# A change to a kernel

A Trainium2 kernel in raw Bass. Each change is traced through the code before it is run; then its result is given, and at the end why.

## The inputs

From the reference program:

~~~python
kernel_name = 'mk_gnn_preln_d4_gnn_r8_b4bd47'
~~~

The reference program's inputs, by name, type and shape:

~~~text
x: float32 [12500, 64]
src: int32 [200000]
dst: int32 [200000]
edge_attr_32: float32 [200000, 32]
edge_type_9: int32 [200000]
L0_gnn_weights: float32 [3, 18, 64, 64]
L0_gnn_biases: float32 [3, 18, 64]
L1_gnn_W: float32 [768, 64]
L1_gnn_b: float32 [64]
L1_gnn_gamma: float32 [64]
L1_gnn_beta: float32 [64]
L3_gnn_We: float32 [64, 32]
L3_gnn_be: float32 [64]
L3_gnn_W1: float32 [64, 64]
L3_gnn_b1: float32 [64]
L3_gnn_W2: float32 [64, 64]
L3_gnn_b2: float32 [64]
~~~

## The kernel

This version passes the check below. Parts that the changes do not touch are left out, as marked.

~~~python
import concourse.bass as bass
from concourse import mybir
from contextlib import ExitStack
FP32 = mybir.dt.float32
BF16 = mybir.dt.bfloat16
FP16 = mybir.dt.float16
I32 = mybir.dt.int32
ALU = mybir.AluOpType
ACT = mybir.ActivationFunctionType
AX = mybir.AxisListType
P = 128
NODES, F, EDGES, EDGE_F, REL = 12500, 64, 200000, 32, 9
NT = -(-NODES // P)
NPAD = NT * P
LAST = NPAD - 1
TILES = 1568
EPAD = TILES * P
BODY = 16
GRP = 4
PAR = BODY // GRP
ITERS = TILES // BODY
KEYS = NT * REL
KH = KEYS // 2
LANE = 1 << 11
# ... lines 25 to 32 left out
PAD_KEY = 3e38
MID = 6271.5
CH = 7
NCH = NT // CH
REL8 = REL - 1
# ... lines 38 to 44 stand in the diff
def at(i, g):
    return i + g // PAR, g % PAR
def pipeline(eng, *stages):
    depth = len(stages) - 1
    def body(i, first=False, last=False):
# ... lines 50 to 57 left out
    body(0, first=True)
# ... lines 59 to 67 left out
def build(nc, x3, srcL, dstL, dstprev, typeL, attrT, w0, w1, b1r, gam, bet,
          weT, g1T, g1b, g2T, out):
    ctx = ExitStack()
    with ctx:
# ... lines 72 to 74 left out
        def unique(name):
            names[name] = names.get(name, 0) + 1
            return f"{name}_{names[name]}"
        def sem(name):
            return ctx.enter_context(nc.semaphore(name))
        def sems(name, n):
            return [sem(f"{name}{i}") for i in range(n)]
        bank = [ctx.enter_context(nc.psum_tensor(f"bank{i}", [P, 512], FP32)) for i in range(8)]
        htab = [nc.dram_tensor(f"htab{i}", [NPAD, F], FP32).ap() for i in range(3)]
# ... lines 84 to 86 left out
        dst_blocks, src_blocks = (nc.dram_tensor(f"{o}_blocks", [N_BLK, ROW], FP32).ap() for o in ("dst", "src"))
        XF = sb("X", [P, NT * F])
        X = XF[:, :].rearrange("p (a f) -> p a f", f=F)
        HY = sb("HY", [P, 2 * NT * F])
        H = HY[:, 0:NT * F].rearrange("p (a f) -> p a f", f=F)
        Y = HY[:, NT * F:2 * NT * F].rearrange("p (a f) -> p a f", f=F)
        Z = sb("Z", [P, NT * F])
        SQ = Z[:, 0:NT * F].rearrange("p (a f) -> p a f", f=F)
        by_dst, by_src = (
            {"row": sb(f"row_{o}", [P, TILES + BODY], I32), "gate": sb(f"gate_{o}", [P, TILES], BF16),
             "same": sb(f"same_{o}", [P, 1]), "chain": sb(f"chain_{o}", [P, 1]),
             "first_end": sb(f"first_end_{o}", [P, 1], I32)} for o in ("dst", "src"))
        gate_max = sb("gate_max", [P, TILES], BF16)
        same_max, chain_max = sb("same_max", [P, 1]), sb("chain_max", [P, 1])
        lane_base = sb("lane_base", [P, 1])
        lane_sign = sb("lane_sign", [P, 2 * 7])
        ident = sb("ident", [P, P])
        ident_b = sb("ident_b", [P, P], BF16)
        ones = sb("ones", [P, P])
# ... lines 106 to 110 left out
        eps_c = sb("eps_c", [P, 1])
        zero_c = sb("zero_c", [P, 1])
        C = sb("C", [P, NT, 2 * REL])
        col = {n: sb("col_" + n, [P, NT]) for n in
               ("cnt", "deg", "rcnt", "has", "neghas", "rdeg", "amp", "att", "t0", "t1", "mean", "rstd",
                "has_out")}
        end_i = sb("end_i", [P, NT + 2 * CH], I32)
        out_end_i = sb("out_end_i", [P, NT + 2 * CH], I32)
        key_buf = [Z[:, k * LANE:k * LANE + LANE] for k in range(2)]
# ... lines 120 to 140 left out
        with ExitStack() as st:
            def tmp(name, shape, dt=FP32):
                return st.enter_context(nc.sbuf_tensor(unique(name), shape, dt))
# ... lines 144 to 155 left out
            with nc.Block() as block:
                @block.sync
                def _(sp):
                    sp.dma_start(src_i, srcL).then_inc(ldi, 16)
                    sp.dma_start(dst_i, dstL).then_inc(ldi, 16)
                    sp.dma_start(type_i, typeL).then_inc(ldi, 16)
                    sp.dma_start(dstprev_i[:, :], dstprev).then_inc(ldi, 16)
# ... lines 163 to 165 left out
                    def step(ins):
                        ins.then_inc(cst, 1)
                        n[0] += 1
                        pool.wait_ge(cst, n[0])
# ... lines 170 to 198 left out
                def _(dve):
                    n = [0]
                    def step(ins):
                        ins.then_inc(prep, 1)
                        n[0] += 1
# ... lines 204 to 235 left out
                    seen()
# ... lines 237 to 245 stand in the diff
            run = sem("run")
            srt, swap_asked, swapped = sem("so_step"), sem("so_ask"), sem("so_swapped")
            heads_hot, weighed, blk_pe, blocks_out, blocks_found = (
                sem("heads_hot"), sem("weighed"), sem("blk_pe"), sem("blocks_out"), sem("blocks_found"))
            dst_in, dst_kept, dst_read, dst_done = sem("dst_in"), sem("dst_kept"), sem("dst_read"), sem("dst_done")
            blk_in, blk_read, pre_kept, keys_in = (
                sems("blk_in", 2), sem("blk_read"), sem("pre_kept"), sem("keys_in"))
# ... lines 253 to 292 left out
            last = tmp("last", [P, 1], I32)
# ... lines 294 to 300 stand in the diff
                def step(ins):
                    ins.then_inc(srt, 1)
                    n[0] += 1
                def seen():
                    dve.wait_ge(srt, n[0])
                def halves(t, w):
                    v = t.rearrange("p (m u w) -> p m u w", u=2, w=w)
                    return v[:, :, 0, :], v[:, :, 1, :]
                def exchange(outs, ins):
                    seen()
                    step(dve.tensor_tensor(outs[0], ins[0], ins[1], ALU.min))
                    step(dve.tensor_tensor(outs[1], ins[0], ins[1], ALU.max))
                    at[0] ^= 1
                def distance(w):
                    a = at[0]
                    exchange(halves(key_buf[1 - a], w), halves(key_buf[a], w))
                def pairs():
# ... lines 318 to 328 stand in the diff
                    step(dve.tensor_tensor(dst[:, :, 0], lo, hi[:, :, ::-1, :], ALU.min))
                    step(dve.tensor_tensor(dst[:, :, 1], lo[:, :, ::-1, :], hi, ALU.max))
                    at[0] ^= 1
                def flip(k):
                    a = at[0]
                    seen()
                    step(dve.tensor_scalar(key_buf[1 - a], key_buf[a], sign[k], None, ALU.mult))
                    at[0] ^= 1
# ... lines 337 to 341 left out
                def quadrants(bit):
# ... lines 343 to 348 left out
                    step(dve.scalar_tensor_tensor(key_buf[a], key_buf[1 - a], -1.0, key_buf[a], ALU.mult,
                                                  ALU.min))
                def within_lane():
# ... lines 352 to 365 stand in the diff
                step(dve.tensor_tensor(dst[:, 0::2], src[:, 0::2], src[:, 1::2][:, ::-1], ALU.min))
                step(dve.tensor_tensor(dst[:, 1::2], src[:, 0::2][:, ::-1], src[:, 1::2], ALU.max))
# ... lines 368 to 407 left out
            def wide(c, h):
                return col[c][:, h].unsqueeze(2).broadcast_to([P, NT // 2, F])
            def center(dve, step, k):
                h = halves_of_nodes[k]
                step(dve.tensor_reduce(col["t0"][:, h], X[:, h, :], AX.X, ALU.add))
                step(dve.tensor_scalar(col["mean"][:, h], col["t0"][:, h], 1.0 / F, None, ALU.mult))
                step(dve.tensor_tensor(H[:, h, :], X[:, h, :], wide("mean", h), ALU.subtract))
            def spread(dve, step, k):
                dve.wait_ge(ln_a, k + 1)
                step(dve.tensor_reduce(col["t0"][:, halves_of_nodes[k]], SQ[:, halves_of_nodes[k], :], AX.X, ALU.add))
# ... lines 418 to 421 left out
                step(dve.scalar_tensor_tensor(H[:, h, :], H[:, h, :], 0.0, wide("rstd", h), ALU.max, ALU.mult))
# ... lines 423 to 469 left out
                    def step(ins):
                        ins.then_inc(run, 1)
                        n[0] += 1
                        return n[0]
# ... lines 474 to 727 left out
            def tmp(name, shape, dt=FP32):
                return st.enter_context(nc.sbuf_tensor(unique(name), shape, dt))
# ... lines 730 to 736 left out
                    def step(ins):
                        ins.then_inc(nd, 1)
                        nn[0] += 1
                        dve.wait_ge(nd, nn[0])
# ... lines 741 to 767 left out
                    step(dve.tensor_scalar(ta[:, :], col["t0"][:, :], 1e-12, None, ALU.max))
# ... lines 769 to 787 left out
                def _(act):
                    act.wait_ge(nd, 6)
                    act.activation(col["t0"][:, :], col["deg"][:, :], ACT.Ln, bias=1.0).then_inc(nd_act, 1)
# ... lines 791 to 800 left out
        def norm(i, table):
# ... lines 802 to 804 left out
            def wide(c, h):
                return col[c][:, h].unsqueeze(2).broadcast_to([P, NT // 2, F])
            with nc.Block() as block:
                @block.vector
                def _(dve):
                    def step(ins):
                        ins.then_inc(v, 1)
                        n[0] += 1
                        dve.wait_ge(v, n[0])
                    for h in parts:
                        step(dve.tensor_reduce(col["t0"][:, h], X[:, h, :], AX.X, ALU.add))
                        step(dve.tensor_scalar(col["mean"][:, h], col["t0"][:, h], 1.0 / F, None, ALU.mult))
                        step(dve.tensor_tensor(H[:, h, :], X[:, h, :], wide("mean", h), ALU.subtract))
                    for k, h in enumerate(parts):
                        dve.wait_ge(a, a0 + k + 1)
                        step(dve.tensor_reduce(col["t0"][:, h], SQ[:, h, :], AX.X, ALU.add))
                    for k, h in enumerate(parts):
                        dve.wait_ge(a, a0 + k + 3)
# ... lines 823 to 830 stand in the diff
                        act.wait_ge(v, v0 + 3 * k + 3)
                        act.activation(SQ[:, h, :], H[:, h, :], ACT.Square).then_inc(a, 1)
                    for k, h in enumerate(parts):
                        act.wait_ge(v, v0 + 7 + k)
                        act.activation(col["t1"][:, h], col["t0"][:, h], ACT.Sqrt, bias=eps_c[:, :],
                                       scale=1.0 / F).then_inc(a, 1)
# ... lines 837 to 845 left out
        def relational():
# ... lines 847 to 851 left out
            with ExitStack() as st:
                def tmp(name, shape, dt=FP32):
                    return st.enter_context(nc.sbuf_tensor(unique(name), shape, dt))
# ... lines 855 to 877 left out
                with nc.Block() as block:
# ... lines 879 to 955 left out
                    def _(dve):
# ... lines 957 to 1002 left out
                            both(i * 2 + 2, 0)
# ... lines 1004 to 1013 stand in the diff
# ... lines 1014 to 1016 left out
                parts = 2 if with_max else 1
                with nc.Block() as block:
                    @block.tensor
                    def _(pe):
                        for q in range(parts):
                            pe.transpose(bank[0][0:sums, q * P:q * P + P], last[:, q * P:q * P + sums], ident[:, :])
                        for q, gate in enumerate((order["chain"], chain_max)[:parts]):
                            mm = pe.matmul(bank[1][:, q * P:q * P + P], gate[:, :].broadcast_to([P, P]), ident[:, :],
# ... lines 1025 to 1051 stand in the diff
                    @block.gpsimd
                    def _(pool):
# ... lines 1054 to 1117 stand in the diff
                        pipeline(dve, runs)
                    @block.sync
                    def _(sp):
                        def store(i, g):
                            n, b = i * PAR + g, g % 2
                            sp.wait_ge(sum_done, n * GRP + GRP + 1)
# ... lines 1124 to 1128 left out
                        for b in range(2):
                            sp.wait_ge(sent[b], ITERS * PAR // 2 * 16)
                carry_over(r1, 4 * F, Wo[:, 1, GRP - 1, :], by_dst, with_max=True)
        def pna_nodes(table):
            RING = 4
            wl, fetched = sem("pn_wl"), sems("pn_fetched", RING)
            mean_done, ms_done, var_done, std_done = (
# ... lines 1136 to 1156 stand in the diff
                R = tmp("R", [P, RING, CH, 4 * F])
# ... lines 1158 to 1160 left out
                bias = tmp("bias", [P, F])
# ... lines 1162 to 1168 stand in the diff
                var = tmp("var", [P, F])
                fac = tmp("fac", [P, F])
                fac2 = tmp("fac2", [P, F])
# ... lines 1172 to 1179 stand in the diff
                        sp.dma_start(W[:, :, :], w1).then_inc(wl, 16)
                        sp.dma_start(bias[:, :], b1r).then_inc(wl, 16)
                        sp.dma_start(gamma[:, :], gam).then_inc(wl, 16)
                        sp.dma_start(beta[:, :], bet).then_inc(wl, 16)
# ... lines 1184 to 1190 stand in the diff
                    def _(pool):
                        for c in range(NCH):
                            wait(pool, t_done, (c - RING + 1) * CH)
                            for k in range(CH):
                                m = c * CH + k
# ... lines 1196 to 1201 stand in the diff
                        def step(ins):
                            ins.then_inc(bn, 1)
                            n[0] += 1
                            dve.wait_ge(bn, n[0])
                        def means(c):
                            q = c % RING
                            dve.wait_ge(fetched[q], (c // RING + 1) * (CH * 16))
                            dve.tensor_tensor(R[:, q, :, 0:P], R[:, q, :, 0:P],
                                              col["rdeg"][:, nodes(c)].unsqueeze(2).broadcast_to([P, CH, P]), ALU.mult
                                              ).then_inc(mean_done, 1)
# ... lines 1212 to 1218 left out
                        def linear(m, first, end):
# ... lines 1220 to 1232 left out
                            if first <= k < end:
                                dve.wait_ge(y_2, k + 1)
# ... lines 1235 to 1240 stand in the diff
                                                   ALU.add))
                            dve.wait_ge(bn_pe, 1)
                            step(dve.tensor_scalar(mu[:, :], bank[4][:, 0:F], -1.0 / SHIFT_OF, None, ALU.mult))
                            step(dve.tensor_tensor(bias[:, :], bias[:, :], mu[:, :], ALU.add))
                            dve.tensor_tensor(Y[:, nodes(0), :], Y[:, nodes(0), :],
# ... lines 1246 to 1251 stand in the diff
                        means(0)
                        variance(0)
                        for m in range(CH + 2):
# ... lines 1255 to 1279 stand in the diff
                        step(dve.reciprocal(fac2[:, :], fac[:, :]))
                        step(dve.tensor_tensor(fac2[:, :], fac2[:, :], gamma[:, :], ALU.mult))
# ... lines 1282 to 1311 stand in the diff
                        pe.wait_ge(wl, 4 * 16)
                        pe.wait_ge(signed, 1)
                        def transpose(m):
# ... lines 1315 to 1317 left out
                            wait(pe, aT_done, m - 1)
# ... lines 1319 to 1321 left out
                        def product(m):
                            pe.wait_ge(aT_done, m + 1)
                            wait(pe, y_read, m - 3)
                            for h in range(2):
# ... lines 1326 to 1361 stand in the diff
                            act.wait_ge(mean_done, c + 1)
                            wait(act, var_done, (c - 1) * 2)
                            act.activation(ms[:, c % 2, :, :], R[:, c % RING, :, 0:F], ACT.Square).then_inc(ms_done, 1)
# ... lines 1365 to 1373 left out
                        def y_squares(c):
# ... lines 1375 to 1377 left out
                            if c == NCH - 1:
                                act.wait_ge(bn, 4)
                            act.activation(SQ[:, nodes(c), :], Y[:, nodes(c), :], ACT.Square).then_inc(squared, 1)
                        squares(0)
                        roots(0)
                        for m in range(NT):
                            evacuate(m)
# ... lines 1385 to 1417 stand in the diff
            with ExitStack() as st:
                def tmp(name, shape, dt=FP32):
                    return st.enter_context(nc.sbuf_tensor(unique(name), shape, dt))
                win = tmp("win", [P, PAR, GRP], I32)
                G = tmp("G", [P, PAR, GRP, F])
# ... lines 1423 to 1473 left out
            def nodes(c):
                return slice(c * CH, c * CH + CH)
            def per_node(name, c):
                return col[name][:, nodes(c)].unsqueeze(2).broadcast_to([P, CH, F])
            with ExitStack() as st:
                def tmp(name, shape, dt=FP32):
                    return st.enter_context(nc.sbuf_tensor(unique(name), shape, dt))
# ... lines 1481 to 1503 left out
                            dve.tensor_reduce(col["t0"][:, nodes(c)], X[:, nodes(c), :], AX.X, ALU.add
                                              ).then_inc(summed, 1)
                            dve.wait_ge(summed, c + 1)
                            dve.tensor_scalar(col["mean"][:, nodes(c)], col["t0"][:, nodes(c)], 1.0 / F, None, ALU.mult
                                              ).then_inc(means, 1)
                            dve.wait_ge(means, c + 1)
                            dve.tensor_tensor(H[:, nodes(c), :], X[:, nodes(c), :], per_node("mean", c), ALU.subtract
                                              ).then_inc(centered, 1)
                            dve.wait_ge(dev_sq, c + 1)
                            dve.tensor_reduce(col["t0"][:, nodes(c)], SQ[:, nodes(c), :], AX.X, ALU.add
                                              ).then_inc(spread_sq, 1)
# ... lines 1515 to 1517 left out
                            dve.scalar_tensor_tensor(H[:, nodes(c), :], H[:, nodes(c), :], 0.0, per_node("rstd", c),
                                                     ALU.max, ALU.mult).then_inc(normed, 1)
# ... lines 1520 to 1528 left out
                    def _(sp):
                        tv = table.rearrange("(p a) f -> p a f", p=P)
                        for c in range(NCH):
                            sp.wait_ge(normed, c + 1)
                            sp.dma_start(tv[:, nodes(c), :], H[:, nodes(c), :]).then_inc(table_in, 16)
                        sp.wait_ge(table_in, NCH * 16)
# ... lines 1535 to 1540 left out
                def tmp(name, shape, dt=FP32):
                    return st.enter_context(nc.sbuf_tensor(unique(name), shape, dt))
# ... lines 1543 to 1575 left out
                    def _(act):
                        def message(i, g):
                            n, b = i * PAR + g, g % 2
                            act.wait_ge(x_done, n + 1)
                            act.activation(D[:, b, :, :], D[:, b, :, :], ACT.Relu).then_inc(d_done, 1)
                        pipeline(act, message)
# ... lines 1582 to 1635 left out
                def tmp(name, shape, dt=FP32):
                    return st.enter_context(nc.sbuf_tensor(unique(name), shape, dt))
# ... lines 1638 to 1647 left out
                    def _(sp):
                        for t, d in ((W1, g1T), (W2, g2T), (b1, g1b)):
                            sp.dma_start(t[:, :], d).then_inc(wl, 16)
                    @block.gpsimd
                    def _(pool):
                        fetch(pool, r3, win, R, win_ready, fetched)
# ... lines 1654 to 1742 left out
            def _(sp):
                sp.dma_start(out, X[:, :, :]).then_inc(stored, 16)
                sp.wait_ge(stored, 16)
# ... lines 1746 to 1753 left out
    dst = np.asarray(dst)
    dst_flat = np.concatenate([dst, np.full(EPAD - EDGES, LAST, dst.dtype)])
    before = np.concatenate([np.full(1, -1, dst.dtype), dst_flat[TILES - 1:-1:TILES]])
# ... lines 1757 to 1761 left out
    def rows(v):
        return np.broadcast_to(np.asarray(v).reshape(1, F), (P, F))
# ... lines 1764 to 1782 left out
~~~

## The check

Each version is built for the chip and then run in the instruction-level simulator with its race detector on. The run must end, and the outputs must be finite and agree with the reference within bounds. A version can fail by a data race, a semaphore race, a deadlock, NaN or inf, wrong values, a read of memory that it has not written, or a refusal by the build. The simulator fills memory that was never written with NaN and refuses most reads of bytes that still belong to an earlier tile.

## Change 1, to the kernel above

~~~diff
--- before.py
+++ after.py
@@ -38,7 +38,7 @@
 AVG_D_LOG = 2.833
 EPS = 1e-5
 BIG = 1e30
-BN_STEPS = 14
+BN_STEPS = 13
 def wait(eng, s, value):
     if not (isinstance(value, int) and value <= 0):
         eng.wait_ge(s, value)
@@ -237,9 +237,14 @@
                     step(dve.tensor_scalar(lane_sign[:, 0:7], bits_i[:, :], -2.0, 1.0, ALU.mult, ALU.add))
                     seen()
                     step(dve.tensor_tensor(lane_sign[:, 8:14], lane_sign[:, 0:6], lane_sign[:, 1:7], ALU.mult))
-                    step(dve.tensor_copy(key_buf[0][:, 0:TILES], key_f))
-                    for t in key_buf:
-                        step(dve.memset(t[:, TILES:LANE], PAD_KEY))
+                    first = key_buf[0].rearrange("p (j t) -> p j t", t=2)
+                    sign = lane_sign[:, 0:1]
+                    half = LANE // 2
+                    step(dve.tensor_scalar(first[:, :, 0], key_f[:, 0:half], sign, None, ALU.mult))
+                    step(dve.tensor_scalar(first[:, 0:TILES - half, 1], key_f[:, half:TILES], sign, None, ALU.mult))
+                    step(dve.tensor_scalar(first[:, TILES - half:half, 1],
+                                           zero_c[:, 0:1].broadcast_to([P, LANE - TILES]), PAD_KEY, sign,
+                                           ALU.add, ALU.mult))
                     split(src_i, ia, ib)
                     step(dve.scalar_tensor_tensor(by_dst["row"][:, 0:TILES], ia, float(NT), ib, ALU.mult, ALU.add))
                     step(dve.tensor_copy(ident_b[:, :], ident[:, :]))
@@ -294,7 +299,7 @@
             last_id = tmp("last_id", [P, 1], I32)
             heads_copied = (24, 53)
             sign = {n: lane_sign[:, n:n + 1] for n in range(14)}
-            swaps, final = ((1, 5), (0, 6), (1, 5)), 0
+            swaps, final = ((0, 5), (1, 6), (0, 5)), 1
             halves_of_nodes = (slice(0, NT // 2), slice(NT // 2, NT))
             def sort_keys(dve):
                 n, at, swap_no = [0], [0], [0]
@@ -318,11 +323,9 @@
                     a = at[0]
                     exchange((key_buf[1 - a][:, 0::2], key_buf[1 - a][:, 1::2]),
                              (key_buf[a][:, 0::2], key_buf[a][:, 1::2]))
-                def filled(t, w):
-                    return t[:, 0:-(-TILES // w) * w]
                 def mirrored(k):
                     a = at[0]
-                    src, dst = (filled(key_buf[q], 4 * k).rearrange("p (m u j t) -> p m u j t", u=2, j=k, t=2)
+                    src, dst = (key_buf[q].rearrange("p (m u j t) -> p m u j t", u=2, j=k, t=2)
                                 for q in (a, 1 - a))
                     lo, hi = src[:, :, 0], src[:, :, 1]
                     seen()
@@ -352,14 +355,10 @@
                     pairs()
                     for b in range(9, -1, -1):
                         distance(2 << b)
-                def filled_distance(w):
-                    a = at[0]
-                    exchange(halves(filled(key_buf[1 - a], 2 * w), w), halves(filled(key_buf[a], 2 * w), w))
                 for b in range(10):
                     mirrored(1 << b)
                     for d in range(b - 1, -1, -1):
-                        filled_distance(2 << d)
-                flip(0)
+                        distance(2 << d)
                 a = at[0]
                 src, dst = key_buf[a], key_buf[1 - a]
                 seen()
@@ -823,8 +822,6 @@
                         step(dve.reciprocal(col["rstd"][:, h], col["t1"][:, h]))
                         step(dve.scalar_tensor_tensor(H[:, h, :], H[:, h, :], 0.0, wide("rstd", h), ALU.max,
                                                       ALU.mult))
-                    for h in parts:
-                        step(dve.tensor_tensor(X[:, h, :], X[:, h, :], H[:, h, :], ALU.add))
                 @block.scalar
                 def _(act):
                     for k, h in enumerate(parts):
@@ -1004,10 +1001,13 @@
                         both(NT // 2 - 2, 1)
                         both(NT // 2 - 1, 0, last=True)
                         add_mean(NT // 2 - 1, 0)
+        CARRY = ("up", "rows", "joined", "run", "down", "fixed", "put")
+        carried = {s: sem(f"co_{s}") for s in CARRY}
+        carry_counts = {s: 0 for s in CARRY}
         def carry_over(table, width, last, order, with_max=False):
             sums = min(width, P)
-            up, rows_in, joined, run, down, fixed, put = (
-                sem(unique(f"co_{s}")) for s in ("up", "rows", "joined", "run", "down", "fixed", "put"))
+            up, rows_in, joined, run, down, fixed, put = (carried[s] for s in CARRY)
+            before = dict(carry_counts)
             with ExitStack() as st:
                 def tmp(name, shape, dt=FP32):
                     return st.enter_context(nc.sbuf_tensor(unique(name), shape, dt))
@@ -1025,27 +1025,27 @@
                                            start=True, stop=True)
                         mm.then_inc(up, 1)
                         for q in range(parts):
-                            pe.wait_ge(run, q + 2)
+                            pe.wait_ge(run, before["run"] + q + 2)
                             pe.transpose(bank[2 + q][:, 0:sums], total[0:sums, q, 0:P], ident[0:sums, 0:sums]
                                          ).then_inc(down, 1)
                     @block.scalar
                     def _(act):
-                        act.wait_ge(up, 1)
+                        act.wait_ge(up, before["up"] + 1)
                         act.activation(lasts[0:sums, 0:parts * P], bank[0][0:sums, 0:parts * P], ACT.Copy
                                        ).then_inc(joined, 1)
                     @block.vector
                     def _(dve):
                         dve.memset(total[:, :, 0:1], 0.0).then_inc(run, 1)
-                        dve.wait_ge(joined, 1)
+                        dve.wait_ge(joined, before["joined"] + 1)
                         for q, (op0, op1) in enumerate(((ALU.mult, ALU.add), (ALU.add, ALU.max))[:parts]):
-                            dve.wait_ge(run, q + 1)
+                            dve.wait_ge(run, before["run"] + q + 1)
                             dve.tensor_tensor_scan(total[0:sums, q, 1:P + 1], bank[1][0:sums, q * P:q * P + P],
                                                    lasts[0:sums, q * P:q * P + P], 0.0 if q == 0 else -BIG, op0, op1
                                                    ).then_inc(run, 1)
-                        dve.wait_ge(rows_in, 16)
+                        dve.wait_ge(rows_in, before["rows"] + 16)
                         for q, (gate, op0, op1) in enumerate(((order["same"], ALU.mult, ALU.add),
                                                               (same_max, ALU.add, ALU.max))[:parts]):
-                            dve.wait_ge(down, q + 1)
+                            dve.wait_ge(down, before["down"] + q + 1)
                             a = ends[:, q * P:q * P + sums]
                             dve.scalar_tensor_tensor(a, bank[2 + q][:, 0:sums], gate[:, :], a, op0, op1
                                                      ).then_inc(fixed, 1)
@@ -1054,64 +1054,90 @@
                         at = bass.IndirectOffsetOnAxis(order["first_end"][:, 0:1], 0)
                         pool.indirect_dma_start(ends[:, :], None, table, at, bounds_check=EPAD - 1, oob_is_err=True
                                                 ).then_inc(rows_in, 16)
-                        pool.wait_ge(fixed, parts)
+                        pool.wait_ge(fixed, before["fixed"] + parts)
                         pool.indirect_dma_start(table, at, ends[:, :], None, bounds_check=EPAD - 1, oob_is_err=True
                                                 ).then_inc(put, 16)
-                        pool.wait_ge(put, 16)
+                        pool.wait_ge(put, before["put"] + 16)
+            for name, more in (("up", 1), ("rows", 16), ("joined", 1), ("run", 1 + parts), ("down", parts),
+                               ("fixed", parts), ("put", 16)):
+                carry_counts[name] += more
         def pna_edges():
             win_ready, gathered = sem("pe_win_ready"), sems("pe_gathered", PAR)
-            parts_done, sum_done, max_done = sem("pe_parts"), sem("pe_sum"), sem("pe_max")
+            squares_in, signed_in, negative = sem("pe_squares"), sem("pe_signed"), sem("pe_negative")
+            sum_done, max_done = sem("pe_sum"), sem("pe_max")
             sent = sems("pe_sent", 2)
             with ExitStack() as st:
                 def tmp(name, shape, dt=FP32):
                     return st.enter_context(nc.sbuf_tensor(unique(name), shape, dt))
                 win = tmp("win", [P, PAR, GRP], I32)
-                G = tmp("G", [P, PAR, GRP, 3 * F])
+                G = tmp("G", [P, PAR, GRP, F])
+                minus = tmp("minus", [P, P])
                 Wo = tmp("Wo", [P, 2, GRP, 4 * F])
                 out_v = r1.rearrange("(p t) f -> p t f", p=P)
+                def parts(g, h):
+                    return bank[2 * g + h][:, 0:6 * F].rearrange("p (s k f) -> p s k f", s=3, k=2)
                 with nc.Block() as block:
                     @block.gpsimd
                     def _(pool):
                         def gather(i, g):
                             n = i * PAR + g
                             pool.wait_ge(win_ready, n + 1)
-                            wait(pool, max_done, (n - PAR) * GRP + GRP)
+                            wait(pool, signed_in, n - PAR + 1)
+                            wait(pool, squares_in, n - PAR + 1)
                             pool.sem_inc(pool_passed, 1)
                             for k in range(GRP):
                                 pool.indirect_dma_start(
-                                    G[:, g, k, F:2 * F], None, htab[0],
+                                    G[:, g, k, :], None, htab[0],
                                     bass.IndirectOffsetOnAxis(win[:, g, k:k + 1], 0)).then_inc(gathered[g], 16)
                         pipeline(pool, gather)
+                    @block.tensor
+                    def _(pe):
+                        pe.wait_ge(negative, 1)
+                        def signed(i, g):
+                            n = i * PAR + g
+                            pe.wait_ge(gathered[g], i * (GRP * 16) + GRP * 16)
+                            wait(pe, max_done, (n - PAR) * GRP + GRP)
+                            for h in range(2):
+                                x = G[:, g, 2 * h:2 * h + 2, :].rearrange("p k f -> p (k f)")
+                                pe.matmul(bank[2 * g + h][:, 0:2 * F], minus[:, :], x, start=True, stop=True)
+                                mm = pe.matmul(bank[2 * g + h][:, 2 * F:4 * F], ident[:, :], x, start=True, stop=True)
+                            mm.then_inc(signed_in, 1)
+                        pipeline(pe, signed)
                     @block.scalar
                     def _(act):
-                        def parts(i, g):
+                        def squares(i, g):
+                            n = i * PAR + g
                             act.wait_ge(gathered[g], i * (GRP * 16) + GRP * 16)
-                            act.activation(G[:, g, :, 2 * F:3 * F], G[:, g, :, F:2 * F], ACT.Square
-                                           ).then_inc(parts_done, 1)
-                            act.activation(G[:, g, :, 0:F], G[:, g, :, F:2 * F], ACT.Copy, scale=-1.0
-                                           ).then_inc(parts_done, 1)
-                        pipeline(act, parts)
+                            wait(act, max_done, (n - PAR) * GRP + GRP)
+                            for h in range(2):
+                                sq = act.activation(parts(g, h)[:, 2], G[:, g, 2 * h:2 * h + 2, :], ACT.Square)
+                            sq.then_inc(squares_in, 1)
+                        pipeline(act, squares)
                     @block.vector
                     def _(dve):
+                        dve.tensor_scalar(minus[:, :], ident[:, :], -1.0, None, ALU.mult).then_inc(negative, 1)
                         dve.memset(Wo[:, 1, GRP - 1, :], 0.0).then_inc(sum_done, 1)
+                        def halves(v):
+                            return v.rearrange("p (s f) -> p s f", s=2)
                         def sources(n, g):
                             dve.tensor_copy(win[:, g, :], by_dst["row"][:, bass.ds(n * GRP, GRP)]
                                             ).then_inc(win_ready, 1)
                         def runs(i, g):
                             n, b = i * PAR + g, g % 2
-                            dve.wait_ge(parts_done, n * 2 + 2)
+                            dve.wait_ge(signed_in, n + 1)
+                            dve.wait_ge(squares_in, n + 1)
                             wait(dve, sent[b], (i * 2 + g // 2) * 16)
                             sources(n + PAR, g)
                             for k in range(GRP):
                                 before = Wo[:, b, k - 1, :] if k else Wo[:, 1 - b, GRP - 1, :]
-                                t = bass.ds(n * GRP + k, 1)
+                                t, of_k = bass.ds(n * GRP + k, 1), parts(g, k // 2)[:, :, k % 2, :]
                                 dve.wait_ge(sum_done, n * GRP + k + 1)
-                                dve.scalar_tensor_tensor(Wo[:, b, k, 0:2 * F], before[:, 0:2 * F],
-                                                         by_dst["gate"][:, t], G[:, g, k, F:3 * F], ALU.mult, ALU.add
+                                dve.scalar_tensor_tensor(halves(Wo[:, b, k, 0:2 * F]), halves(before[:, 0:2 * F]),
+                                                         by_dst["gate"][:, t], of_k[:, 1:3], ALU.mult, ALU.add
                                                          ).then_inc(sum_done, 1)
                                 wait(dve, max_done, n * GRP + k)
-                                dve.scalar_tensor_tensor(Wo[:, b, k, 2 * F:4 * F], before[:, 2 * F:4 * F],
-                                                         gate_max[:, t], G[:, g, k, 0:2 * F], ALU.add, ALU.max
+                                dve.scalar_tensor_tensor(halves(Wo[:, b, k, 2 * F:4 * F]), halves(before[:, 2 * F:4 * F]),
+                                                         gate_max[:, t], of_k[:, 0:2], ALU.add, ALU.max
                                                          ).then_inc(max_done, 1)
                         for g in range(PAR):
                             sources(g, g)
@@ -1136,21 +1162,19 @@
                 sem("pn_mean"), sem("pn_ms"), sem("pn_var"), sem("pn_std"))
             t_done, aT_done, y_done = sem("pn_t"), sem("pn_aT"), sem("pn_y")
             y_1, y_2, y_read = sem("pn_y1"), sem("pn_y2"), sem("pn_yread")
-            signed, moved, summed, squared = (
-                sem(f"pn_{s}") for s in ("signed", "moved", "summed", "squared"))
-            bn, bn_pe, bn_act = sem("pn_bn"), sem("pn_bn_pe"), sem("pn_bn_act")
-            x_new, means_in, spreads, rooted, turned, centered, normed, normed_act, table_in = (
-                sem(f"pn_{s}") for s in ("x_new", "means_in", "spreads", "rooted", "turned", "centered", "normed", "normed_act",
-                                         "table"))
+            residual, signed, moved, summed, squared, summed_sq = (
+                sem(f"pn_{s}") for s in ("residual", "signed", "moved", "summed", "squared", "summed_sq"))
+            bn, bn_pe, bn_act, scaled = sem("pn_bn"), sem("pn_bn_pe"), sem("pn_bn_act"), sem("pn_scaled")
+            x_new, centered, dev_sq, spread_sq, rooted, normed, table_in = (
+                sem(f"pn_{s}") for s in ("x_new", "centered", "dev_sq", "spread_sq", "rooted", "normed", "table"))
             y_bank = (2, 3, 6, 7)
             WIDE = 2 * CH
             WIDES = NT // WIDE
-            BY_ACT = 8
             SHIFT_OF = CH * P
             def nodes(c):
                 return slice(c * CH, c * CH + CH)
-            def wide(k, first=0):
-                return slice(k * WIDE + first, k * WIDE + WIDE)
+            def wide(k):
+                return slice(k * WIDE, k * WIDE + WIDE)
             with ExitStack() as st:
                 def tmp(name, shape, dt=FP32):
                     return st.enter_context(nc.sbuf_tensor(unique(name), shape, dt))
@@ -1162,7 +1186,7 @@
                 gamma = tmp("gamma", [P, F])
                 beta = tmp("beta", [P, F])
                 accs = tmp("accs", [P, 3, F])
-                junk = tmp("junk", [P, 2, F])
+                S = tmp("S", [P, 2, CH, F])
                 acc = tmp("acc", [P, 2, F])
                 mu = tmp("mu", [P, F])
                 mu_sq = tmp("mu_sq", [P, F])
@@ -1172,8 +1196,8 @@
                 off = tmp("off", [P, F])
                 def wide_nodes(t):
                     return t[:, :].unsqueeze(1).broadcast_to([P, WIDE, F])
-                def per_node(name, k, first):
-                    return col[name][:, wide(k, first)].unsqueeze(2).broadcast_to([P, WIDE - first, F])
+                def per_node(name, k):
+                    return col[name][:, wide(k)].unsqueeze(2).broadcast_to([P, WIDE, F])
                 with nc.Block() as block:
                     @block.sync
                     def _(sp):
@@ -1184,7 +1208,6 @@
                         tv = table.rearrange("(p a) f -> p a f", p=P)
                         for k in range(WIDES):
                             sp.wait_ge(normed, k + 1)
-                            sp.wait_ge(normed_act, k + 1)
                             sp.dma_start(tv[:, wide(k), :], H[:, wide(k), :]).then_inc(table_in, 16)
                         sp.wait_ge(table_in, WIDES * 16)
                     @block.gpsimd
@@ -1196,6 +1219,14 @@
                                 pool.indirect_dma_start(R[:, c % RING, k, :], None, r1,
                                                         bass.IndirectOffsetOnAxis(end_i[:, m:m + 1], 0)
                                                         ).then_inc(fetched[c % RING], 16)
+                        pool.tensor_tensor(X[:, :, :], X[:, :, :], H[:, :, :], ALU.add).then_inc(residual, 1)
+                        pool.wait_ge(bn, BN_STEPS)
+                        for k in range(1, WIDES):
+                            pool.tensor_tensor(Y[:, wide(k), :], Y[:, wide(k), :], wide_nodes(fac2), ALU.mult
+                                               ).then_inc(scaled, 1)
+                            pool.wait_ge(scaled, 2 * k - 1)
+                            pool.tensor_tensor(Y[:, wide(k), :], Y[:, wide(k), :], wide_nodes(off), ALU.add
+                                               ).then_inc(scaled, 1)
                     @block.vector
                     def _(dve):
                         n = [0]
@@ -1235,6 +1266,16 @@
                                 dve.scalar_tensor_tensor(Y[:, k, :], bank[y_bank[k % 4]][:, 0:F],
                                                          col["has"][:, k:k + 1], accs[:, k % 3, :], ALU.mult, ALU.add
                                                          ).then_inc(y_read, 1)
+                        def add_up(c):
+                            dve.wait_ge(y_read, c * CH + CH)
+                            wait(dve, summed, c)
+                            dve.tensor_tensor(S[:, 0, :, :], S[:, 0, :, :], Y[:, nodes(c), :], ALU.add
+                                              ).then_inc(summed, 1)
+                        def add_up_squares(c):
+                            dve.wait_ge(squared, c + 1)
+                            wait(dve, summed_sq, c)
+                            dve.tensor_tensor(S[:, 1, :, :], S[:, 1, :, :], SQ[:, nodes(c), :], ALU.add
+                                              ).then_inc(summed_sq, 1)
                         def shift_all():
                             dve.wait_ge(y_read, CH)
                             step(dve.tensor_reduce(acc[:, 0, :], Y[:, nodes(0), :].rearrange("p a f -> p f a"), AX.X,
@@ -1246,6 +1287,7 @@
                                               mu[:, :].unsqueeze(1).broadcast_to([P, CH, F]), ALU.add
                                               ).then_inc(moved, 1)
                             dve.wait_ge(moved, 1)
+                        dve.memset(S[:, :, :, :], 0.0)
                         dve.wait_ge(wl, 4 * 16)
                         dve.tensor_scalar(W[0:F, 1, :], W[0:F, 1, :], -1.0, None, ALU.mult).then_inc(signed, 1)
                         dve.wait_ge(signed, 1)
@@ -1255,25 +1297,31 @@
                             linear(m, 0, CH)
                             if m == 3:
                                 means(1)
-                            elif m == 5:
                                 variance(1)
                         shift_all()
                         for m in range(CH, NT + 2):
                             linear(m, CH, NT)
-                            c = m // CH + 1
-                            if m % CH == 3 and c < NCH:
-                                means(c)
-                            elif m % CH == 5 and c < NCH:
-                                variance(c)
+                            c = m // CH
+                            if m % CH == 2 and c <= NCH - 1:
+                                add_up(c - 1)
+                            elif m % CH == 3 and c + 1 < NCH:
+                                means(c + 1)
+                            elif m % CH == 4 and c + 1 < NCH:
+                                variance(c + 1)
+                            elif m % CH == 6 and c <= NCH - 1:
+                                add_up_squares(c - 1)
                         dve.wait_ge(y_read, NT)
                         step(dve.tensor_scalar(Y[:, NT - 1, :], Y[:, NT - 1, :], real[:, :], None, ALU.mult))
-                        for q in range(2):
-                            dve.wait_ge(summed, 2 * NCH - 1 + q)
-                            step(dve.tensor_reduce(acc[:, q, :], bank[4 + q][:, 0:CH * F].rearrange("p (a f) -> p f a", f=F),
-                                                   AX.X, ALU.add))
-                        step(dve.tensor_scalar(mu[:, :], acc[:, 0, :], 1.0 / NODES, None, ALU.mult))
+                        add_up(NCH - 1)
+                        add_up_squares(NCH - 1)
+                        dve.wait_ge(summed, NCH)
+                        dve.wait_ge(summed_sq, NCH)
+                        step(dve.tensor_reduce(acc[:, :, :], S[:, :, :, :].rearrange("p s a f -> p s f a"), AX.X,
+                                               ALU.add))
+                        dve.wait_ge(bn_pe, 2)
+                        step(dve.tensor_scalar(mu[:, :], bank[5][:, 0:F], 1.0 / NODES, None, ALU.mult))
                         step(dve.tensor_tensor(mu_sq[:, :], mu[:, :], mu[:, :], ALU.mult))
-                        step(dve.scalar_tensor_tensor(var[:, :], acc[:, 1, :], 1.0 / NODES, mu_sq[:, :], ALU.mult,
+                        step(dve.scalar_tensor_tensor(var[:, :], bank[5][:, F:2 * F], 1.0 / NODES, mu_sq[:, :], ALU.mult,
                                                       ALU.subtract))
                         step(dve.tensor_scalar(var[:, :], var[:, :], 0.0, None, ALU.max))
                         dve.wait_ge(bn_act, 1)
@@ -1282,30 +1330,34 @@
                         step(dve.scalar_tensor_tensor(mu_sq[:, :], mu[:, :], -1.0, fac2[:, :], ALU.mult, ALU.mult))
                         step(dve.tensor_tensor(off[:, :], mu_sq[:, :], beta[:, :], ALU.add))
                         assert n[0] == BN_STEPS, n[0]
-                        def new_x(k):
-                            step(dve.tensor_tensor(Y[:, wide(k), :], Y[:, wide(k), :], wide_nodes(fac2), ALU.mult))
-                            step(dve.tensor_tensor(Y[:, wide(k), :], Y[:, wide(k), :], wide_nodes(off), ALU.add))
+                        step(dve.tensor_tensor(Y[:, wide(0), :], Y[:, wide(0), :], wide_nodes(fac2), ALU.mult))
+                        step(dve.tensor_tensor(Y[:, wide(0), :], Y[:, wide(0), :], wide_nodes(off), ALU.add))
+                        def front(k):
+                            wait(dve, scaled, 2 * k)
                             dve.scalar_tensor_tensor(X[:, wide(k), :], Y[:, wide(k), :], 0.0, X[:, wide(k), :], ALU.max,
                                                      ALU.add).then_inc(x_new, 1)
                             dve.wait_ge(x_new, k + 1)
                             step(dve.tensor_reduce(col["t0"][:, wide(k)], X[:, wide(k), :], AX.X, ALU.add))
-                            dve.tensor_scalar(col["mean"][:, wide(k)], col["t0"][:, wide(k)], 1.0 / F, None, ALU.mult
-                                              ).then_inc(means_in, 1)
+                            step(dve.tensor_scalar(col["mean"][:, wide(k)], col["t0"][:, wide(k)], 1.0 / F, None, ALU.mult))
+                            dve.tensor_tensor(H[:, wide(k), :], X[:, wide(k), :], per_node("mean", k), ALU.subtract
+                                              ).then_inc(centered, 1)
+                        def spread(k):
+                            dve.wait_ge(dev_sq, k + 1)
+                            dve.tensor_reduce(col["t0"][:, wide(k)], SQ[:, wide(k), :], AX.X, ALU.add
+                                              ).then_inc(spread_sq, 1)
                         def scale(k):
-                            dve.wait_ge(means_in, k + 1)
-                            dve.tensor_tensor(H[:, wide(k, BY_ACT), :], X[:, wide(k, BY_ACT), :],
-                                              per_node("mean", k, BY_ACT), ALU.subtract).then_inc(centered, 1)
                             dve.wait_ge(rooted, k + 1)
                             step(dve.reciprocal(col["rstd"][:, wide(k)], col["t1"][:, wide(k)]))
-                            dve.scalar_tensor_tensor(col["t0"][:, wide(k)], col["mean"][:, wide(k)], -1.0,
-                                                     col["rstd"][:, wide(k)], ALU.mult, ALU.mult).then_inc(turned, 1)
                             dve.wait_ge(centered, k + 1)
-                            dve.scalar_tensor_tensor(H[:, wide(k, BY_ACT), :], H[:, wide(k, BY_ACT), :], 0.0,
-                                                     per_node("rstd", k, BY_ACT), ALU.max, ALU.mult).then_inc(normed, 1)
-                        new_x(0)
+                            dve.scalar_tensor_tensor(H[:, wide(k), :], H[:, wide(k), :], 0.0, per_node("rstd", k),
+                                                     ALU.max, ALU.mult).then_inc(normed, 1)
+                        dve.wait_ge(residual, 1)
+                        front(0)
                         for k in range(1, WIDES):
-                            new_x(k)
+                            spread(k - 1)
+                            front(k)
                             scale(k - 1)
+                        spread(WIDES - 1)
                         scale(WIDES - 1)
                     @block.tensor
                     def _(pe):
@@ -1326,36 +1378,18 @@
                                 mm = pe.matmul(bank[y_bank[m % 4]][:, 0:3 * F], aT[:, m % 2, h, :], W[:, h, :],
                                                start=h == 0, stop=h == 1)
                             mm.then_inc(y_done, 1)
-                        def add_up(c):
-                            pe.wait_ge(y_read, c * CH + CH)
-                            if c == 0:
-                                pe.wait_ge(moved, 1)
-                            if c == NCH - 1:
-                                pe.wait_ge(bn, 4)
-                            pe.matmul(bank[4][:, 0:CH * F], ones[:, :], Y[:, nodes(c), :].rearrange("p a f -> p (a f)"),
-                                      start=c == 0, stop=c == NCH - 1).then_inc(summed, 1)
-                        def add_up_squares(c):
-                            pe.wait_ge(squared, c + 1)
-                            pe.matmul(bank[5][:, 0:CH * F], ones[:, :], SQ[:, nodes(c), :].rearrange("p a f -> p (a f)"),
-                                      start=c == 0, stop=c == NCH - 1).then_inc(summed, 1)
                         transpose(0)
                         for m in range(NT):
-                            c = m // CH
-                            if (m + 1) % CH:
+                            if m + 1 < NT:
                                 transpose(m + 1)
                             product(m)
                             if m == CH - 1:
                                 pe.wait_ge(bn, 1)
                                 pe.matmul(bank[4][:, 0:F], ones[:, :], acc[:, 0, :], start=True, stop=True
                                           ).then_inc(bn_pe, 1)
-                            if (m + 1) % CH == 0 and m + 1 < NT:
-                                transpose(m + 1)
-                            if m % CH == 3 and c:
-                                add_up(c - 1)
-                            elif m % CH == 5 and c:
-                                add_up_squares(c - 1)
-                        add_up(NCH - 1)
-                        add_up_squares(NCH - 1)
+                        pe.wait_ge(bn, 5)
+                        pe.matmul(bank[5][:, 0:2 * F], ones[:, :], acc[:, :, :].rearrange("p s f -> p (s f)"), start=True,
+                                  stop=True).then_inc(bn_pe, 1)
                     @block.scalar
                     def _(act):
                         def squares(c):
@@ -1385,33 +1419,18 @@
                             c = m // CH
                             if m % CH == 3 and c:
                                 y_squares(c - 1)
-                            if m % CH == 5 and c + 1 < NCH:
+                            if m % CH == 4 and c + 1 < NCH:
                                 squares(c + 1)
-                            elif m % CH == 6 and c + 1 < NCH:
                                 roots(c + 1)
                         y_squares(NCH - 1)
-                        act.wait_ge(bn, 10)
+                        act.wait_ge(bn, 9)
                         act.activation(fac[:, :], var[:, :], ACT.Sqrt, bias=eps_c[:, :]).then_inc(bn_act, 1)
-                        def spread(k):
-                            act.wait_ge(means_in, k + 1)
-                            for a in range(k * WIDE, k * WIDE + WIDE):
-                                wait(act, spreads, a - 1)
-                                act.activation(junk[:, a % 2, :], X[:, a, :], ACT.Square, bias=col["mean"][:, a:a + 1],
-                                               scale=-1.0, accum_out=col["t1"][:, a:a + 1]).then_inc(spreads, 1)
-                            act.wait_ge(spreads, k * WIDE + WIDE)
-                            act.activation(col["t1"][:, wide(k)], col["t1"][:, wide(k)], ACT.Sqrt, bias=eps_c[:, :],
+                        for k in range(WIDES):
+                            act.wait_ge(centered, k + 1)
+                            act.activation(SQ[:, wide(k), :], H[:, wide(k), :], ACT.Square).then_inc(dev_sq, 1)
+                            act.wait_ge(spread_sq, k + 1)
+                            act.activation(col["t1"][:, wide(k)], col["t0"][:, wide(k)], ACT.Sqrt, bias=eps_c[:, :],
                                            scale=1.0 / F).then_inc(rooted, 1)
-                        def rows(k):
-                            act.wait_ge(turned, k + 1)
-                            for a in range(k * WIDE, k * WIDE + BY_ACT):
-                                last = act.activation(H[:, a, :], X[:, a, :], ACT.Relu, bias=col["t0"][:, a:a + 1],
-                                                      scale=col["rstd"][:, a:a + 1])
-                            last.then_inc(normed_act, 1)
-                        spread(0)
-                        for k in range(1, WIDES):
-                            spread(k)
-                            rows(k - 1)
-                        rows(WIDES - 1)
         def sum_edges():
             win_ready, gathered, sum_done, sent = (
                 sem("se_win"), sems("se_gathered", PAR), sem("se_sum"), sems("se_sent", 2))
~~~

### Trace

1. The hunks, in order.
- `BN_STEPS` goes from 14 to 13.
- Sort preparation: keys are multiplied by `lane_sign[:, 0:1]` and interleaved into `key_buf[0]`, with the pad made from `zero_c`. The memsets of both tails go.
- Sort body: `filled`, `filled_distance` and `flip(0)` go; `swaps` and `final` change.
- `norm`: the two `X += H` steps go.
- `carry_over`: seven shared semaphores with base counts.
- `pna_edges`: `G` narrows to F. PE writes `-x` and `x`, and ACT writes squares, into banks `2*g+h`. New tile `minus`; new semaphores `signed_in`, `squares_in`, `negative`.
- `pna_nodes`: Pool does the residual and the scaling of Y. DVE sums into `S`, one matmul goes to bank 5, and the final norm is rearranged.

2. Does the sort preparation fill all of `key_buf[0]`? `half` = 1024 and TILES - half = 544. Column t=0 takes keys 0..1023. Column t=1 takes keys 1024..1567 into rows 0..543, and pads fill rows 544..1023, which is 480 = LANE - TILES. All 2048 are written. `key_buf[1]` needs no fill, because each full-width exchange writes a whole buffer. The pad is (0 + 3e38) times ±1, which is finite. The sign is visible, since `seen()` follows its write. The writer of `zero_c` and its order against DVE are in lines left out; nothing is claimed there.

3. Does the buffer parity hold? `mirrored` runs 10 times and the distances 0+1+...+9 = 45 times. That gave 55 toggles plus `flip(0)` = 56, and now gives 55. Every later buffer index flips: (1,5),(0,6),(1,5) becomes (0,5),(1,6),(0,5), and `final` goes from 0 to 1. Signing before the sort leaves both interleaved sequences ascending in the signed key. The next min/max against the reversed partner splits low from high in either direction. Closed by `swaps, final = ((0, 5), (1, 6), (0, 5)), 1`.

4. `carry_over`, counts. With parts=2, `run` gets one memset and two scans = 3, matching `1 + parts`. PE waits base+2 and base+3; DVE waits base+1 and base+2. `rows` and `put` advance by 16, and `up` and `joined` by 1. `down` and `fixed` advance by parts. Each last increment is waited on inside its own block. This closes.

5. `pna_edges`, shapes. Each bank view is 6F = 384 fp32 = 1536 bytes, inside 2 KiB. `s=0` is `-x`, `s=1` is `x`, `s=2` is the square. The sum takes `of_k[:, 1:3]` and the max `of_k[:, 0:2]`, the same pairs as the old `G` columns. Each DVE operation has only one PSUM input. Two `start=True` matmuls in one bank accumulate nothing, so cleared bits do no harm. `minus` is written by DVE and announced by `negative`, on which PE waits.

6. `pna_edges`, reuse. For n=0..3 the guards are non-positive and skipped. At n=4, Pool waits `signed_in` >= 1 and `squares_in` >= 1, so G slot 0 has been read by both. PE and ACT wait `max_done` >= 4, and the sum of each k sits ahead of its max in DVE's strict FIFO. For n=6271, the last, the threshold is 6267*4+4 = 25072, already reached by group 6267. `win[g]` is rewritten only after `signed_in`, which follows the gathers that read it. No cycle forms, because beyond this group's gather PE and ACT wait on earlier groups, and so does that gather.

7. Who holds bank `2*g+h` between the gather and DVE? PE waits `gathered[g]` and `max_done`, then runs `pe.matmul(bank[2 * g + h][:, 0:2 * F], ...)` and the one on `2 * F:4 * F`. ACT waits the same two values and runs `act.activation(parts(g, h)[:, 2], ...)`, columns 4F:6F of the same bank, all 128 partitions. For g=0, both are released by `gathered[0]` >= 64 (PE also needs `negative`), and both start at bank 0, then bank 1. Is either ordered after the other? PE never waits on `squares_in` and ACT never waits on `signed_in`; only Pool and DVE wait on them. No edge exists. The columns are disjoint, so no byte is written twice. The Trainium skill's PSUM page says that two different engines on one bank and quadrant at once collide even at disjoint columns, and that a colliding ScalarE write is mostly dropped. Nothing closes this: a PSUM bank conflict, open in every group.

8. `norm` and the residual. X += H moves to Pool, with `residual` waited on before `front(0)` writes X or H. H stays intact until then in the printed lines. The store's waits in `norm` are in lines left out.

9. BN counts. `shift_all` gives 3, the last-row scale 4, the reduce into `acc` 5, `mu` 6, `mu_sq` 7, `var` 8, the clamp 9, the reciprocal 10, gamma 11, `mu_sq` 12, `off` 13. PE waits 5, ACT waits 9, Pool waits 13; all match. `acc[:, 0, :]` is rewritten only after `bn_pe` 1.

10. `add_up(c - 1)` runs at m = 9, 16, ..., 93 for chunks 0..12, and `add_up_squares` at m = 13, ..., 97. The finals take chunk 13, so `summed` and `summed_sq` reach 14. The memset of `S` has no increment, but the later `signed` wait and DVE's FIFO stand between it and `add_up(0)`.

11. Could `variance(1)` at m=3 stall? It needs ACT's `squares(1)` after `evacuate(4)`, hence PE's `transpose(4)`, which follows `product(2)` with a `y_read` guard of -1. The printed lines show no cycle.

12. Pool scaling: for k=1 the multiply makes `scaled` 1, is waited on, and the add makes 2; `front(1)` waits 2. At k=6 the wait is 11 and `front(6)` waits 12. ACT's Y reads ended before `bn` 5. In `scale(k)`, `rooted` follows ACT's read of H. This closes.

13. Space: `S` adds 3584 bytes and `junk` gives back 512. `pna_edges` shrinks. Small growth, no sum needed.

14. Weighing: counts, sort parity, reuse and values hold in the printed lines. The one open fault is step 7, PE and ACT writing one PSUM bank with no edge between them, from the first group. Bytes are disjoint, so a byte-only detector would let it through, and a pass stays possible. The forecast is a bank conflict.

Verdict before the run: it fails with a data race (chance of passing: 46 in 100).

### Result

The version failed with a data race.

~~~text
PsumBankConflict: PSUM bank conflict (core 0): PE WRITE(bank0) and the earlier Activation WRITE(bank0) both use PSUM bank 0, partitions 0-31, and nothing orders them: the earlier instruction is Activation instruction #1018 and engine PE is only synchronized with Activation instructions through #1017.
Prior Instruction I-3388 : ACT Activation wait:S[pe_gathered0]>=64 out=[dt.float32@bank0_set+256:[[512, 128], [1, 128]]] in=[dt.float32@G_1_set:[[1024, 128], [1, 128]], 0, 1, 0] func=ActivationFunctionType.Square 
Current Instruction I-3281 :  PE Matmult wait:S[pe_gathered0]>=64 out=[dt.float32@bank0_set:[[512, 128], [1, 128]]] in=[dt.float32@G_1_set:[[1024, 128], [1, 128]], dt.float32@minus_1_set:[[128, 128], [1, 128]]] start_tensor_calc=True stop_tensor_calc=True tile_size=(128, 128) tile_position=(0, 0) 
~~~

## Trying a fix

Step 7 found this fault. The message names its pair: ACT #1018, the Square at bank0+256, and the PE matmul with `minus` into bank 0, both released by `pe_gathered0` >= 64. One repair is to order each group's two writers; letting ACT wait on `signed_in` does so.

~~~diff
--- before.py
+++ after.py
@@ -1108,4 +1108,5 @@
                         def squares(i, g):
                             n = i * PAR + g
+                            act.wait_ge(signed_in, n + 1)
                             act.wait_ge(gathered[g], i * (GRP * 16) + GRP * 16)
                             wait(act, max_done, (n - PAR) * GRP + GRP)
~~~

`signed_in` reaches n + 1 after all four matmuls of group n, so ACT enters both banks behind PE. PE returns to them at group n + 4 behind `max_done`, which DVE raises only after waiting on `squares_in`; both directions are ordered. PE waits on nothing ACT does in the same group, so no cycle forms. No count or space changes. What remains is a second fault hidden so far, most likely in `pna_nodes` or in left-out lines. Chance of passing: 86 in 100.

The patched version passed the check.

The run confirms that ordering ACT's squares behind PE's matmuls removes the reported conflict; no second fault showed in the simulator, and the patched version was not run on a chip. The patch cures the fault. It gives up the overlap of ACT's squares with PE's matmuls in one group. ACT's older waits on `gathered[g]` and `max_done` stay, though `signed_in` already implies both. The other hunks passed together; no run tested one alone.

## Why change 1 failed

The deciding rule is in the Trainium skill's PSUM page: two engines on one bank and quadrant need an order, even at disjoint columns. Before the change ACT wrote the square and the negative into SBUF tile `G`, so these lines shared no PSUM bank. A chip could be harmed too: the page measured errors and mostly dropped ScalarE writes when such accesses overlap.

The trace in hindsight. Step 7 decided it. Step 6 is false where it says "For n=6271, the last, the threshold is 6267*4+4 = 25072, already reached by group 6267". There are 1568 / 4 = 392 groups, so the last n is 391, the threshold is 387*4+4 = 1552, and group 387 reaches it; the conclusion about reuse holds. Step 14's doubt about a byte-only detector is settled: the check reports conflicts by bank. Step 11 rested partly on left-out lines of `evacuate` and `variance`; the patched version shares them and ended, which clears that order in the simulator only. Steps 2 and 8 said openly that their deciding lines were left out.

To carry over. When a change makes two engines access the same quadrant of one PSUM bank, look for a chain of waits, direct or through other engines, that puts one access after the other's completion; a common starting semaphore and disjoint columns give no order.
